# Folding the residual into the weights, spreading the mask with the tensor engine, and redistributing the bias and low-part work

A Trainium2 kernel in raw Bass, reviewed for correctness before it was run.

## The reference

~~~python
import numpy as np
import jax
import jax.numpy as jnp
def _softmax(x, axis=-1):
    return jax.nn.softmax(x, axis=axis)
def _gelu(x):
    return jax.nn.gelu(x, approximate=True)
def _silu(x):
    return jax.nn.silu(x)
def _sigmoid(x):
    return jax.nn.sigmoid(x)
def _layernorm(x, axis=-1, eps=1e-05):
    m = jnp.mean(x, axis=axis, keepdims=True)
    v = jnp.var(x, axis=axis, keepdims=True)
    return (x - m) / jnp.sqrt(v + eps)
def _scatter_add(tgt, idx, src, axis=0):
    return tgt.at[idx].add(src)
def _segment_sum(src, seg, n):
    return jax.ops.segment_sum(src, seg, n)
kernel_name = 'mk_cond_resid_d1_seqx_r4_7cbe75'
def setup_inputs(seed: int=0):
    np.random.seed(seed)
    _w = jnp.asarray
    def _rec_inputs():
        import jax
        import jax.numpy as jnp
        _rk = jax.random.key(seed)
        x = 7.22e-05 + 1 * jax.random.normal(jax.random.fold_in(_rk, 1), (32, 256, 256), jnp.float32)
        _lenS = 256 - jax.random.randint(jax.random.fold_in(_rk, 7), (32,), 0, max(1, 256 // 4) + 1, jnp.int32)
        _lenS2 = 256 - jax.random.randint(jax.random.fold_in(_rk, 8), (32,), 0, max(1, 256 // 4) + 1, jnp.int32)
        cond_8 = jax.random.uniform(jax.random.fold_in(_rk, 11), (32, 8), jnp.float32, 0.0, 0.999837)
        return (x, cond_8)
    x, cond_8 = _rec_inputs()
    def _L0_cond_setup():
        import jax, jax.numpy as jnp
        import numpy as np
        key = jax.random.key(seed)
        k1, k2, k3, k4, k5 = jax.random.split(key, 5)
        B, N, T, O, G = (32, 64, 256, 256, 8)
        x = jax.random.normal(k1, (B, N, T), dtype=jnp.float32)
        y = jax.random.uniform(k2, (B, G), dtype=jnp.float32)
        weight = jax.random.normal(k3, (G, O, T), dtype=jnp.float32) * (1.0 / np.sqrt(T))
        mask = jax.random.uniform(k4, (O, T), dtype=jnp.float32)
        bias = jax.random.normal(k5, (O,), dtype=jnp.float32)
        return {'x': x, 'y': y, 'weight': weight, 'mask': mask, 'bias': bias}
    _L0_cond_all = _L0_cond_setup()
    _L0_cond_in = {k: v for k, v in _L0_cond_all.items() if k in ('weight', 'mask', 'bias')}
    del _L0_cond_all
    return {'x': x, 'cond_8': cond_8, 'L0_cond_weight': _L0_cond_in['weight'], 'L0_cond_mask': _L0_cond_in['mask'], 'L0_cond_bias': _L0_cond_in['bias']}
def reference(x, cond_8, L0_cond_weight, L0_cond_mask, L0_cond_bias):
    import jax
    import jax.numpy as jnp
    def _L0_cond_ref(x, y, weight, mask, bias):
        import jax, jax.numpy as jnp
        import numpy as np
        masked_w = weight * mask[None, :, :]
        w_bot = jnp.einsum('bg,got->bot', y, masked_w)
        return jnp.einsum('bnt,bot->bno', x, w_bot) + bias
    x = x + _L0_cond_ref(x, cond_8, L0_cond_weight, L0_cond_mask, L0_cond_bias)
    return x
_drawn_inputs = setup_inputs
def setup_inputs(seed=0):
    import zlib
    import numpy as np
    out = dict(_drawn_inputs(seed))
    spreads = {}
    factors = {}
    for name, (base, spread) in spreads.items():
        noise = np.random.default_rng([zlib.crc32(name.encode()), seed]).standard_normal(out[name].shape)
        drawn = base * np.exp(spread * noise) if base else spread * noise
        out[name] = jnp.asarray(drawn.astype(out[name].dtype))
    for name, factor in factors.items():
        out[name] = (out[name] * factor).astype(out[name].dtype)
    return out
~~~

## The kernel before

This version passed the check below.

~~~python
from contextlib import ExitStack
import concourse.bass as bass
from concourse import mybir
P = 128
F32 = mybir.dt.float32
F32R = mybir.dt.float32r
ALU = mybir.AluOpType
ACT = mybir.ActivationFunctionType
AX_XY = mybir.AxisListType.XY
BANK = 512
TILES = 4
XS = 8
OS = 4
TS = 4
WS = 4
QU = 4
WARM = 7
LOW = 5
def conditional_residual(nc, x, cond, weight, mask, bias, out):
    B, N, T = x.shape
    G, O, _ = weight.shape
    R = P // G
    RT = R // TILES
    ROWS = P // TILES
    KC = T // P
    J = N // P
    PAIRS = B // 2
    CHUNKS = O // (R * QU)
    UNITS = CHUNKS * KC
    PAIR = 2 * J * T
    RUNS = KC * CHUNKS * TILES * QU
    BY_DVE = RUNS * LOW // 8
    assert O == N == T and QU * B * R == 2 * PAIR == 4 * BANK and J * O == BANK
    assert QU * T == PAIR and CHUNKS <= OS and RUNS * 2 * RT == PAIR == 2 * KC * O
    x_dram = x.rearrange("(i b) (p j) t -> i p b (j t)", b=2, j=J)
    out_dram = out.rearrange("(i b) (p j) o -> i p b (j o)", b=2, j=J)
    weight_dram = weight.rearrange("g (c r q) t -> c r g (q t)", r=R, q=QU)
    mask_dram = mask.rearrange("(c r q) t -> c r (q t)", r=R, q=QU)
    with ExitStack() as ctx:
        def sb(name, shape, dt=F32):
            return ctx.enter_context(nc.sbuf_tensor(name, shape, dt))
        def psum(name, shape):
            return ctx.enter_context(nc.psum_tensor(name, shape, F32))
        def sem(name):
            return ctx.enter_context(nc.semaphore(name))
        w_raw = sb("w_raw", [P, RUNS, B, RT])
        w_hi = sb("w_hi", [P, WS, 2, KC * O], F32R)
        w_lo = sb("w_lo", [P, WS, 2, KC * O], F32R)
        weights = sb("weights", [P, CHUNKS, PAIR])
        y = sb("y", [P, B, RT])
        x_ring = sb("x_ring", [P, XS, PAIR])
        out_ring = sb("out_ring", [P, OS, PAIR])
        xt_hi = sb("xt_hi", [P, TS, KC, 2, J, P], F32R)
        xt_lo = sb("xt_lo", [P, TS, KC, 2, J, P], F32R)
        bias_rows = sb("bias_rows", [P, O])
        ident = sb("ident", [P, P])
        cond_rows = sb("cond_rows", [B, G])
        cond_wide = sb("cond_wide", [B, R, G])
        diag = sb("diag", [P, RT])
        slots = psum("slots", [P, 4, PAIR])
        def transposes(i):
            return slots[:, 2 * (i % 2) + 1, :]
        def products(i):
            return slots[:, 2 * (i % 2), :]
        yt_psum = slots[:, 3, 0:B]
        cond_loaded = sem("cond_loaded")
        bias_loaded = sem("bias_loaded")
        ident_zeroed = sem("ident_zeroed")
        ident_ready = sem("ident_ready")
        cond_widened = sem("cond_widened")
        yt_ready = sem("yt_ready")
        diag_ready = sem("diag_ready")
        y_ready = sem("y_ready")
        first_loaded = [sem(f"first_loaded{h}") for h in range(2)]
        chunk_loaded = [sem(f"chunk_loaded{c}") for c in range(1, CHUNKS)]
        first_masked = sem("first_masked")
        chunk_masked = sem("chunk_masked")
        unit_ready = sem("unit_ready")
        raw_by_act = sem("raw_by_act")
        raw_by_dve = sem("raw_by_dve")
        w_hi_ready = sem("w_hi_ready")
        w_lo_by_dve = sem("w_lo_by_dve")
        w_lo_by_pool = sem("w_lo_by_pool")
        x_loaded = [sem(f"x_loaded{s}") for s in range(XS)]
        stored = [sem(f"stored{s}") for s in range(OS)]
        transposed = sem("transposed")
        xt_hi_ready = sem("xt_hi_ready")
        xt_lo_ready = sem("xt_lo_ready")
        x_biased = sem("x_biased")
        products_ready = sem("products_ready")
        half_ready = sem("half_ready")
        half_done = sem("half_done")
        evacuated = sem("evacuated")
        block = ctx.enter_context(nc.Block())
        HALF = PAIR // 2
        def runs(lo, hi, pair):
            s = pair % WS
            raw = w_raw[:, lo:hi, 2 * pair:2 * pair + 2, :]
            parts = [w[:, s].rearrange("p b (m r) -> p m b r", r=RT)[:, lo:hi] for w in (w_hi, w_lo)]
            return raw, parts[0], parts[1]
        def low_weights(engine, queue, i, lo, hi, done):
            queue.wait_ge(w_hi_ready, i + 1)
            raw, high, low = runs(lo, hi, i)
            engine.tensor_tensor(low, raw, high.bitcast(F32), ALU.subtract).then_inc(done, 1)
        @block.sync
        def _(sp):
            def load_pair(i):
                sp.dma_start(x_ring[:, i % XS, :].rearrange("p (b f) -> p b f", b=2),
                             x_dram[i]).then_inc(x_loaded[i % XS], 16)
            sp.dma_start(cond_rows[:], cond).then_inc(cond_loaded, 16)
            for h in range(2):
                cols = slice(h * HALF, (h + 1) * HALF)
                sp.dma_start(weights[:, 0, cols], weight_dram[0, :, :, cols]).then_inc(first_loaded[h], 16)
            for c in range(1, CHUNKS):
                sp.dma_start(weights[:, c, :], weight_dram[c]).then_inc(chunk_loaded[c - 1], 16)
            load_pair(0)
            sp.dma_start(bias_rows[:], bias.rearrange("(a o) -> a o", a=1).broadcast_to([P, O])).then_inc(bias_loaded, 16)
            for i in range(1, XS):
                load_pair(i)
            for i in range(XS, PAIRS):
                sp.wait_ge(x_biased, i - XS + 1)
                load_pair(i)
            for s in range(OS):
                sp.wait_ge(stored[s], 16 * (PAIRS // OS + (s == OS - 1)))
        @block.gpsimd
        def _(pool):
            nc.gpsimd.memset(ident[:], 0.0).then_inc(ident_zeroed, 1)
            pool.wait_ge(ident_zeroed, 1)
            nc.gpsimd.affine_select(out=ident[:], in_=ident[:], compare_op=ALU.not_equal, fill=1.0, base=0,
                                    pattern=[[-1, P]], channel_multiplier=1).then_inc(ident_ready, 1)
            for c in range(1, CHUNKS):
                pool.wait_ge(chunk_loaded[c - 1], 32)
                nc.gpsimd.tensor_tensor(weights[:, c, :], weights[:, c, :], out_ring[:, c, :],
                                        ALU.mult).then_inc(chunk_masked, 1)
            for i in range(PAIRS):
                if i >= WS:
                    pool.wait_ge(products_ready, i - WS + 1)
                low_weights(nc.gpsimd, pool, i, BY_DVE, RUNS, w_lo_by_pool)
                if i == 0:
                    pool.wait_ge(bias_loaded, 16)
                    pool.wait_ge(first_masked, 2)
                    pool.wait_ge(chunk_masked, CHUNKS - 1)
                pool.wait_ge(transposed, i + 1)
                if i >= OS:
                    pool.wait_ge(stored[i % OS], 16 * (i // OS))
                rows = x_ring[:, i % XS, :].rearrange("p (a o) -> p a o", o=O)
                biased = out_ring[:, i % OS, :].rearrange("p (a o) -> p a o", o=O)
                nc.gpsimd.tensor_tensor(biased, rows, bias_rows[:].unsqueeze(1).broadcast_to([P, 2 * J, O]),
                                        ALU.add).then_inc(x_biased, 1)
        @block.tensor
        def _(pe):
            def transpose_pair(i):
                if i < 2:
                    pe.wait_ge(raw_by_dve, UNITS - 1 + i)
                else:
                    pe.wait_ge(xt_lo_ready, i - 1)
                pe.wait_ge(x_loaded[i % XS], 16 * (i // XS + 1))
                src = x_ring[:, i % XS, :].rearrange("p (b j t) -> p b j t", b=2, j=J)
                dst = transposes(i).rearrange("p (k b j n) -> p k b j n", k=KC, b=2, j=J)
                for k in range(KC):
                    for b in range(2):
                        for j in range(J):
                            last = nc.tensor.transpose(dst[:, k, b, j, :], src[:, b, j, k * P:(k + 1) * P], ident[:])
                last.then_inc(transposed, 1)
            def weigh_unit(u):
                c, k = u // KC, u % KC
                whole = slots[:, 2 * (u % 2):2 * (u % 2) + 2, :].rearrange("p s f -> p (s f)")
                if u >= 2:
                    pe.wait_ge(raw_by_act, u - 1)
                    pe.wait_ge(raw_by_dve, u - 1)
                if c > 0 and k == 0:
                    pe.wait_ge(chunk_masked, c)
                for q in range(QU):
                    if c == 0 and k == 0 and q % 2 == 0:
                        pe.wait_ge(first_masked, q // 2 + 1)
                    for i in range(TILES):
                        rows = slice(i * ROWS, (i + 1) * ROWS)
                        at = (i * QU + q) * B * RT
                        last = nc.tensor.matmul(whole[:, at:at + B * RT],
                                                weights[rows, c, q * T + k * P:q * T + (k + 1) * P],
                                                y[rows].rearrange("p b r -> p (b r)"), start=True, stop=True)
                        if q == QU - 1 and (i + 1) % (TILES // 2) == 0:
                            last.then_inc(unit_ready, 1)
            def multiply_pair(i):
                pe.wait_ge(xt_lo_ready, i + 1)
                pe.wait_ge(w_lo_by_dve, i + 1)
                pe.wait_ge(w_lo_by_pool, i + 1)
                if i >= 2:
                    pe.wait_ge(evacuated, i - 1)
                for b in range(2):
                    for j in range(J):
                        dst = products(i)[:, (b * J + j) * O:(b * J + j + 1) * O]
                        for k in range(KC):
                            high, low = xt_hi[:, i % TS, k, b, j, :], xt_lo[:, i % TS, k, b, j, :]
                            wh, wl = (w[:, i % WS, b, k * O:(k + 1) * O] for w in (w_hi, w_lo))
                            nc.tensor.matmul(dst, high, wh, start=(k == 0), stop=False)
                            nc.tensor.matmul(dst, high, wl, start=False, stop=False)
                            last = nc.tensor.matmul(dst, low, wh, start=False, stop=(k == KC - 1))
                    if b == 0 and i == PAIRS - 1:
                        last.then_inc(half_ready, 1)
                last.then_inc(products_ready, 1)
            pe.wait_ge(ident_ready, 1)
            pe.wait_ge(cond_widened, 1)
            nc.tensor.transpose(yt_psum, cond_wide[:].rearrange("b r g -> b (r g)"),
                                ident[0:B, 0:B]).then_inc(yt_ready, 1)
            for _ in range(WARM):
                nc.tensor.matmul(slots[:, 0, 0:P], ident[:], ident[:], start=True, stop=True)
            pe.wait_ge(y_ready, 1)
            for u in range(UNITS):
                weigh_unit(u)
            transpose_pair(0)
            transpose_pair(1)
            multiply_pair(0)
            transpose_pair(2)
            transpose_pair(3)
            for i in range(1, PAIRS):
                multiply_pair(i)
                if i + 3 < PAIRS:
                    transpose_pair(i + 3)
        @block.scalar
        def _(act):
            for h in range(2):
                cols = slice(h * HALF, (h + 1) * HALF)
                act.dma_start(out_ring[:, 0, cols], mask_dram[0, :, cols].unsqueeze(1).broadcast_to([R, G, HALF])
                              ).then_inc(first_loaded[h], 16)
            for c in range(1, CHUNKS):
                act.dma_start(out_ring[:, c, :], mask_dram[c].unsqueeze(1).broadcast_to([R, G, PAIR])
                              ).then_inc(chunk_loaded[c - 1], 16)
            def high_pair(i):
                act.wait_ge(transposed, i + 1)
                if i >= TS:
                    act.wait_ge(products_ready, i - TS + 1)
                nc.scalar.copy(xt_hi[:, i % TS].rearrange("p k b j n -> p (k b j n)"),
                               transposes(i)).then_inc(xt_hi_ready, 1)
            def high_weights(i):
                if i == 0:
                    act.wait_ge(raw_by_act, UNITS)
                    act.wait_ge(raw_by_dve, UNITS)
                if i >= WS:
                    act.wait_ge(products_ready, i - WS + 1)
                raw, high, _ = runs(0, RUNS, i)
                nc.scalar.copy(high, raw).then_inc(w_hi_ready, 1)
            def store_pair(i):
                act.wait_ge(evacuated, i + 1)
                act.dma_start(out_dram[i], out_ring[:, i % OS, :].rearrange("p (b f) -> p b f", b=2)
                              ).then_inc(stored[i % OS], 16)
            for u in range(UNITS):
                act.wait_ge(unit_ready, 2 * u + 1)
                at = (u % KC) * CHUNKS + u // KC
                nc.scalar.copy(w_raw[:].rearrange("p m b r -> p (m b r)")[:, 2 * at * PAIR:(2 * at + 1) * PAIR],
                               slots[:, 2 * (u % 2), :]).then_inc(raw_by_act, 1)
            high_pair(0)
            high_weights(0)
            high_pair(1)
            high_weights(1)
            high_weights(2)
            for i in range(PAIRS - 1):
                if i == 0:
                    high_pair(2)
                if i + 3 < PAIRS:
                    high_pair(i + 3)
                    high_weights(i + 3)
                store_pair(i)
            for b, (done, count) in enumerate(((half_done, 1), (evacuated, PAIRS))):
                act.wait_ge(done, count)
                act.dma_start(out_dram[PAIRS - 1, :, b, :], out_ring[:, OS - 1, b * J * O:(b + 1) * J * O]
                              ).then_inc(stored[OS - 1], 16)
        @block.vector
        def _(dve):
            dve.wait_ge(cond_loaded, 16)
            nc.vector.tensor_copy(cond_wide[:], cond_rows[:].unsqueeze(1).broadcast_to([B, R, G])).then_inc(cond_widened, 1)
            dve.wait_ge(ident_ready, 1)
            nc.vector.tensor_reduce(diag[:], ident[:].rearrange("p (h r g) -> p r h g", h=TILES, r=RT), axis=AX_XY,
                                    op=ALU.add).then_inc(diag_ready, 1)
            dve.wait_ge(diag_ready, 1)
            dve.wait_ge(yt_ready, 1)
            nc.vector.tensor_tensor(y[:], yt_psum.unsqueeze(2).broadcast_to([P, B, RT]),
                                    diag[:].unsqueeze(1).broadcast_to([P, B, RT]), ALU.mult).then_inc(y_ready, 1)
            for h in range(2):
                dve.wait_ge(first_loaded[h], 32)
                cols = slice(h * HALF, (h + 1) * HALF)
                nc.vector.tensor_tensor(weights[:, 0, cols], weights[:, 0, cols], out_ring[:, 0, cols],
                                        ALU.mult).then_inc(first_masked, 1)
            def low_pair(i):
                dve.wait_ge(xt_hi_ready, i + 1)
                high, low = (xt[:, i % TS].rearrange("p k b j n -> p (k b j n)") for xt in (xt_hi, xt_lo))
                nc.vector.tensor_tensor(low, transposes(i), high.bitcast(F32),
                                        ALU.subtract).then_inc(xt_lo_ready, 1)
            def finish(i, lo, hi, done):
                cols = slice(lo * J * O, hi * J * O)
                result = out_ring[:, i % OS, cols].rearrange("p (a r q) -> p a r q", r=RT, q=QU)
                nc.vector.tensor_tensor(result, products(i)[:, cols].rearrange("p (a q r) -> p a r q", r=RT, q=QU),
                                        result, ALU.add).then_inc(done, 1)
            for u in range(UNITS):
                dve.wait_ge(unit_ready, 2 * u + 2)
                at = (u % KC) * CHUNKS + u // KC
                nc.vector.tensor_copy(w_raw[:].rearrange("p m b r -> p (m b r)")[:, (2 * at + 1) * PAIR:(2 * at + 2) * PAIR],
                                      slots[:, 2 * (u % 2) + 1, :]).then_inc(raw_by_dve, 1)
            low_pair(0)
            low_weights(nc.vector, dve, 0, 0, BY_DVE, w_lo_by_dve)
            low_pair(1)
            low_weights(nc.vector, dve, 1, 0, BY_DVE, w_lo_by_dve)
            low_weights(nc.vector, dve, 2, 0, BY_DVE, w_lo_by_dve)
            for i in range(PAIRS - 1):
                dve.wait_ge(products_ready, i + 1)
                dve.wait_ge(x_biased, i + 1)
                finish(i, 0, 2, evacuated)
                if i == 0:
                    low_pair(2)
                if i + 3 < PAIRS:
                    low_pair(i + 3)
                    low_weights(nc.vector, dve, i + 3, 0, BY_DVE, w_lo_by_dve)
            dve.wait_ge(x_biased, PAIRS)
            dve.wait_ge(half_ready, 1)
            finish(PAIRS - 1, 0, 1, half_done)
            dve.wait_ge(products_ready, PAIRS)
            finish(PAIRS - 1, 1, 2, evacuated)
_INS = ["x", "cond_8", "L0_cond_weight", "L0_cond_mask", "L0_cond_bias"]
def kernel(**inputs):
    import numpy as np
    import concourse.bacc as bacc
    from concourse.bass_utils import run_bass_kernel_spmd
    nc = bacc.Bacc("TRN2", target_bir_lowering=False, num_devices=1)
    arrays, args = {}, []
    for name in _INS:
        a = np.ascontiguousarray(inputs[name])
        arrays[f"in_{name}"] = a
        args.append(nc.dram_tensor(f"in_{name}", a.shape, mybir.dt.from_np(a.dtype), kind="ExternalInput").ap())
    shape = inputs["x"].shape
    out = nc.dram_tensor("out", shape, F32, kind="ExternalOutput").ap()
    conditional_residual(nc, *args, out)
    result = run_bass_kernel_spmd(nc, [arrays], core_ids=[0])
    return result.results[0]["out"]
~~~

## The change

The kernel computes x + x·Wᵀ + bias with per-batch weights, in split float32r precision. The change adds an identity to the combined weights in PSUM, using one-hot bf16 matmuls, so the residual comes out of the main product and x is read only by the transposes. The mask is loaded once, compactly, and spread over partitions by 0/1 matmuls. The bias is widened once, and GpSimd now makes the low weight halves of every pair after the first.

~~~diff
--- before.py
+++ after.py
@@ -3,40 +3,42 @@
 from concourse import mybir
 P = 128
 F32 = mybir.dt.float32
 F32R = mybir.dt.float32r
+BF16 = mybir.dt.bfloat16
 ALU = mybir.AluOpType
 ACT = mybir.ActivationFunctionType
+AX_X = mybir.AxisListType.X
 AX_XY = mybir.AxisListType.XY
 BANK = 512
 TILES = 4
+ROWS = P // TILES
 XS = 8
 OS = 4
 TS = 4
 WS = 4
 QU = 4
-WARM = 7
-LOW = 5
+WARM = 2
 def conditional_residual(nc, x, cond, weight, mask, bias, out):
     B, N, T = x.shape
     G, O, _ = weight.shape
     R = P // G
     RT = R // TILES
-    ROWS = P // TILES
     KC = T // P
     J = N // P
     PAIRS = B // 2
     CHUNKS = O // (R * QU)
     UNITS = CHUNKS * KC
     PAIR = 2 * J * T
-    RUNS = KC * CHUNKS * TILES * QU
-    BY_DVE = RUNS * LOW // 8
+    RUNS = UNITS * TILES * QU
+    SPAN = O // CHUNKS
     assert O == N == T and QU * B * R == 2 * PAIR == 4 * BANK and J * O == BANK
-    assert QU * T == PAIR and CHUNKS <= OS and RUNS * 2 * RT == PAIR == 2 * KC * O
+    assert QU * T == PAIR and CHUNKS == OS == TILES == 4 and RUNS * 2 * RT == PAIR == 2 * KC * O
+    assert KC == 2 and SPAN * 2 == P and QU * RT * 2 == ROWS and QU * B * RT == BANK
     x_dram = x.rearrange("(i b) (p j) t -> i p b (j t)", b=2, j=J)
     out_dram = out.rearrange("(i b) (p j) o -> i p b (j o)", b=2, j=J)
     weight_dram = weight.rearrange("g (c r q) t -> c r g (q t)", r=R, q=QU)
-    mask_dram = mask.rearrange("(c r q) t -> c r (q t)", r=R, q=QU)
+    mask_dram = mask.rearrange("(p d) t -> p (d t)", d=2)
     with ExitStack() as ctx:
         def sb(name, shape, dt=F32):
             return ctx.enter_context(nc.sbuf_tensor(name, shape, dt))
         def psum(name, shape):
@@ -46,15 +48,21 @@
         w_raw = sb("w_raw", [P, RUNS, B, RT])
         w_hi = sb("w_hi", [P, WS, 2, KC * O], F32R)
         w_lo = sb("w_lo", [P, WS, 2, KC * O], F32R)
         weights = sb("weights", [P, CHUNKS, PAIR])
+        mask_rows = sb("mask_rows", [P, 2 * T])
         y = sb("y", [P, B, RT])
         x_ring = sb("x_ring", [P, XS, PAIR])
         out_ring = sb("out_ring", [P, OS, PAIR])
         xt_hi = sb("xt_hi", [P, TS, KC, 2, J, P], F32R)
         xt_lo = sb("xt_lo", [P, TS, KC, 2, J, P], F32R)
         bias_rows = sb("bias_rows", [P, O])
+        bias_wide = sb("bias_wide", [P, 2 * J, O])
         ident = sb("ident", [P, P])
+        spread = sb("spread", [P, 2, R, G])
+        one_at = sb("one_at", [P, SPAN + P], BF16)
+        one_of = sb("one_of", [P, QU, B, RT], BF16)
+        firsts = sb("firsts", [P, ROWS])
         cond_rows = sb("cond_rows", [B, G])
         cond_wide = sb("cond_wide", [B, R, G])
         diag = sb("diag", [P, RT])
         slots = psum("slots", [P, 4, PAIR])
@@ -63,46 +71,51 @@
         def products(i):
             return slots[:, 2 * (i % 2), :]
         yt_psum = slots[:, 3, 0:B]
         cond_loaded = sem("cond_loaded")
+        mask_loaded = sem("mask_loaded")
         bias_loaded = sem("bias_loaded")
+        bias_widened = sem("bias_widened")
         ident_zeroed = sem("ident_zeroed")
         ident_ready = sem("ident_ready")
+        firsts_ready = sem("firsts_ready")
+        spread_ready = sem("spread_ready")
+        one_zeroed = sem("one_zeroed")
+        one_ready = sem("one_ready")
         cond_widened = sem("cond_widened")
         yt_ready = sem("yt_ready")
         diag_ready = sem("diag_ready")
         y_ready = sem("y_ready")
         first_loaded = [sem(f"first_loaded{h}") for h in range(2)]
         chunk_loaded = [sem(f"chunk_loaded{c}") for c in range(1, CHUNKS)]
-        first_masked = sem("first_masked")
-        chunk_masked = sem("chunk_masked")
+        mask_spread = sem("mask_spread")
+        mask_by_act = sem("mask_by_act")
+        mask_by_dve = sem("mask_by_dve")
+        masked_by_dve = sem("masked_by_dve")
+        masked_by_pool = sem("masked_by_pool")
         unit_ready = sem("unit_ready")
         raw_by_act = sem("raw_by_act")
         raw_by_dve = sem("raw_by_dve")
         w_hi_ready = sem("w_hi_ready")
-        w_lo_by_dve = sem("w_lo_by_dve")
-        w_lo_by_pool = sem("w_lo_by_pool")
+        w_lo_first = sem("w_lo_first")
+        w_lo_ready = sem("w_lo_ready")
         x_loaded = [sem(f"x_loaded{s}") for s in range(XS)]
         stored = [sem(f"stored{s}") for s in range(OS)]
         transposed = sem("transposed")
         xt_hi_ready = sem("xt_hi_ready")
         xt_lo_ready = sem("xt_lo_ready")
-        x_biased = sem("x_biased")
         products_ready = sem("products_ready")
         half_ready = sem("half_ready")
         half_done = sem("half_done")
         evacuated = sem("evacuated")
         block = ctx.enter_context(nc.Block())
         HALF = PAIR // 2
-        def runs(lo, hi, pair):
-            s = pair % WS
-            raw = w_raw[:, lo:hi, 2 * pair:2 * pair + 2, :]
-            parts = [w[:, s].rearrange("p b (m r) -> p m b r", r=RT)[:, lo:hi] for w in (w_hi, w_lo)]
-            return raw, parts[0], parts[1]
-        def low_weights(engine, queue, i, lo, hi, done):
-            queue.wait_ge(w_hi_ready, i + 1)
-            raw, high, low = runs(lo, hi, i)
-            engine.tensor_tensor(low, raw, high.bitcast(F32), ALU.subtract).then_inc(done, 1)
+        def raw_slot(u, s):
+            flat = w_raw[:].rearrange("p m b r -> p (m b r)")
+            return flat[:, (2 * u + s) * PAIR:(2 * u + s + 1) * PAIR]
+        def parts(i):
+            high, low = (w[:, i % WS].rearrange("p b (m r) -> p m b r", r=RT) for w in (w_hi, w_lo))
+            return w_raw[:, :, 2 * i:2 * i + 2, :], high, low
         @block.sync
         def _(sp):
             def load_pair(i):
                 sp.dma_start(x_ring[:, i % XS, :].rearrange("p (b f) -> p b f", b=2),
@@ -113,13 +126,14 @@
                 sp.dma_start(weights[:, 0, cols], weight_dram[0, :, :, cols]).then_inc(first_loaded[h], 16)
             for c in range(1, CHUNKS):
                 sp.dma_start(weights[:, c, :], weight_dram[c]).then_inc(chunk_loaded[c - 1], 16)
             load_pair(0)
+            load_pair(1)
             sp.dma_start(bias_rows[:], bias.rearrange("(a o) -> a o", a=1).broadcast_to([P, O])).then_inc(bias_loaded, 16)
-            for i in range(1, XS):
+            for i in range(2, XS):
                 load_pair(i)
             for i in range(XS, PAIRS):
-                sp.wait_ge(x_biased, i - XS + 1)
+                sp.wait_ge(transposed, i - XS + 1)
                 load_pair(i)
             for s in range(OS):
                 sp.wait_ge(stored[s], 16 * (PAIRS // OS + (s == OS - 1)))
         @block.gpsimd
@@ -127,27 +141,30 @@
             nc.gpsimd.memset(ident[:], 0.0).then_inc(ident_zeroed, 1)
             pool.wait_ge(ident_zeroed, 1)
             nc.gpsimd.affine_select(out=ident[:], in_=ident[:], compare_op=ALU.not_equal, fill=1.0, base=0,
                                     pattern=[[-1, P]], channel_multiplier=1).then_inc(ident_ready, 1)
-            for c in range(1, CHUNKS):
-                pool.wait_ge(chunk_loaded[c - 1], 32)
-                nc.gpsimd.tensor_tensor(weights[:, c, :], weights[:, c, :], out_ring[:, c, :],
-                                        ALU.mult).then_inc(chunk_masked, 1)
-            for i in range(PAIRS):
-                if i >= WS:
-                    pool.wait_ge(products_ready, i - WS + 1)
-                low_weights(nc.gpsimd, pool, i, BY_DVE, RUNS, w_lo_by_pool)
-                if i == 0:
-                    pool.wait_ge(bias_loaded, 16)
-                    pool.wait_ge(first_masked, 2)
-                    pool.wait_ge(chunk_masked, CHUNKS - 1)
-                pool.wait_ge(transposed, i + 1)
-                if i >= OS:
-                    pool.wait_ge(stored[i % OS], 16 * (i // OS))
-                rows = x_ring[:, i % XS, :].rearrange("p (a o) -> p a o", o=O)
-                biased = out_ring[:, i % OS, :].rearrange("p (a o) -> p a o", o=O)
-                nc.gpsimd.tensor_tensor(biased, rows, bias_rows[:].unsqueeze(1).broadcast_to([P, 2 * J, O]),
-                                        ALU.add).then_inc(x_biased, 1)
+            nc.gpsimd.memset(one_at[:], 0.0).then_inc(one_zeroed, 1)
+            pool.wait_ge(ident_ready, 1)
+            pool.wait_ge(one_zeroed, 1)
+            nc.gpsimd.tensor_copy(
+                one_at[:, SPAN:2 * SPAN].rearrange("p (i r q) -> p i r q", i=TILES, q=QU),
+                ident[:].rearrange("p (i f) -> p i f", i=TILES)[:, :, 0:QU * RT].rearrange("p i (q r) -> p i r q", r=RT),
+            ).then_inc(one_ready, 1)
+            pool.wait_ge(firsts_ready, 1)
+            nc.gpsimd.tensor_copy(
+                one_of[:], firsts[:, 0:QU * RT].rearrange("p (q r) -> p q r", r=RT).unsqueeze(2).broadcast_to([P, QU, B, RT]),
+            ).then_inc(one_ready, 1)
+            pool.wait_ge(chunk_loaded[1], 16)
+            pool.wait_ge(mask_by_dve, 1)
+            nc.gpsimd.tensor_tensor(weights[:, 2, :], weights[:, 2, :], out_ring[:, 2, :],
+                                    ALU.mult).then_inc(masked_by_pool, 1)
+            pool.wait_ge(bias_loaded, 16)
+            nc.gpsimd.tensor_copy(bias_wide[:], bias_rows[:].unsqueeze(1).broadcast_to([P, 2 * J, O])
+                                  ).then_inc(bias_widened, 1)
+            for i in range(1, PAIRS):
+                pool.wait_ge(w_hi_ready, i + 1)
+                raw, high, low = parts(i)
+                nc.gpsimd.tensor_tensor(low, raw, high.bitcast(F32), ALU.subtract).then_inc(w_lo_ready, 1)
         @block.tensor
         def _(pe):
             def transpose_pair(i):
                 if i < 2:
@@ -161,39 +178,73 @@
                     for b in range(2):
                         for j in range(J):
                             last = nc.tensor.transpose(dst[:, k, b, j, :], src[:, b, j, k * P:(k + 1) * P], ident[:])
                 last.then_inc(transposed, 1)
+            def spread_masks():
+                pe.wait_ge(mask_loaded, 16)
+                pe.wait_ge(spread_ready, 1)
+                for d in range(2):
+                    for c in range(CHUNKS):
+                        rows = slice(c * ROWS, (c + 1) * ROWS)
+                        last = nc.tensor.matmul(slots[:, c, d * BANK:(d + 1) * BANK],
+                                                spread[rows, d].rearrange("p r g -> p (r g)"),
+                                                mask_rows[rows, :], start=True, stop=True)
+                        if d == 1:
+                            last.then_inc(mask_spread, 1)
             def weigh_unit(u):
                 c, k = u // KC, u % KC
                 whole = slots[:, 2 * (u % 2):2 * (u % 2) + 2, :].rearrange("p s f -> p (s f)")
+                diagonal = k == c * KC // CHUNKS
+                if u == 0:
+                    pe.wait_ge(mask_by_act, 1)
+                if u == 1:
+                    pe.wait_ge(mask_by_act, 2)
+                    pe.wait_ge(mask_by_dve, 1)
                 if u >= 2:
                     pe.wait_ge(raw_by_act, u - 1)
                     pe.wait_ge(raw_by_dve, u - 1)
-                if c > 0 and k == 0:
-                    pe.wait_ge(chunk_masked, c)
+                if k == 0:
+                    if c == 0:
+                        pe.wait_ge(masked_by_dve, 2)
+                    elif c == 1:
+                        pe.wait_ge(masked_by_dve, 3)
+                    elif c == 2:
+                        pe.wait_ge(masked_by_pool, 1)
+                    else:
+                        pe.wait_ge(masked_by_dve, 4)
+                if diagonal:
+                    if u == 0:
+                        pe.wait_ge(one_ready, 2)
+                    at = SPAN * (1 - c % 2)
+                    for i in range(TILES):
+                        rows = slice(i * ROWS, (i + 1) * ROWS)
+                        nc.tensor.matmul(whole[:, i * BANK:(i + 1) * BANK], one_at[rows, at:at + P],
+                                         one_of[rows].rearrange("p q b r -> p (q b r)"), start=True, stop=False)
                 for q in range(QU):
-                    if c == 0 and k == 0 and q % 2 == 0:
-                        pe.wait_ge(first_masked, q // 2 + 1)
                     for i in range(TILES):
                         rows = slice(i * ROWS, (i + 1) * ROWS)
                         at = (i * QU + q) * B * RT
                         last = nc.tensor.matmul(whole[:, at:at + B * RT],
                                                 weights[rows, c, q * T + k * P:q * T + (k + 1) * P],
-                                                y[rows].rearrange("p b r -> p (b r)"), start=True, stop=True)
-                        if q == QU - 1 and (i + 1) % (TILES // 2) == 0:
+                                                y[rows].rearrange("p b r -> p (b r)"), start=not diagonal,
+                                                stop=not diagonal or q == QU - 1)
+                        if q == QU - 1 and i % 2 == 1:
                             last.then_inc(unit_ready, 1)
             def multiply_pair(i):
                 pe.wait_ge(xt_lo_ready, i + 1)
-                pe.wait_ge(w_lo_by_dve, i + 1)
-                pe.wait_ge(w_lo_by_pool, i + 1)
+                if i == 0:
+                    pe.wait_ge(w_lo_first, 1)
+                else:
+                    pe.wait_ge(w_lo_ready, i)
                 if i >= 2:
                     pe.wait_ge(evacuated, i - 1)
                 for b in range(2):
                     for j in range(J):
                         dst = products(i)[:, (b * J + j) * O:(b * J + j + 1) * O]
                         for k in range(KC):
                             high, low = xt_hi[:, i % TS, k, b, j, :], xt_lo[:, i % TS, k, b, j, :]
-                            wh, wl = (w[:, i % WS, b, k * O:(k + 1) * O] for w in (w_hi, w_lo))
+                            wh, wl = (w[:, i % WS, b].rearrange("p (c k f) -> p k c f", k=KC, f=SPAN)[:, k]
+                                      for w in (w_hi, w_lo))
                             nc.tensor.matmul(dst, high, wh, start=(k == 0), stop=False)
                             nc.tensor.matmul(dst, high, wl, start=False, stop=False)
                             last = nc.tensor.matmul(dst, low, wh, start=False, stop=(k == KC - 1))
                     if b == 0 and i == PAIRS - 1:
@@ -205,8 +256,9 @@
                                 ident[0:B, 0:B]).then_inc(yt_ready, 1)
             for _ in range(WARM):
                 nc.tensor.matmul(slots[:, 0, 0:P], ident[:], ident[:], start=True, stop=True)
             pe.wait_ge(y_ready, 1)
+            spread_masks()
             for u in range(UNITS):
                 weigh_unit(u)
             transpose_pair(0)
             transpose_pair(1)
@@ -218,15 +270,9 @@
                 if i + 3 < PAIRS:
                     transpose_pair(i + 3)
         @block.scalar
         def _(act):
-            for h in range(2):
-                cols = slice(h * HALF, (h + 1) * HALF)
-                act.dma_start(out_ring[:, 0, cols], mask_dram[0, :, cols].unsqueeze(1).broadcast_to([R, G, HALF])
-                              ).then_inc(first_loaded[h], 16)
-            for c in range(1, CHUNKS):
-                act.dma_start(out_ring[:, c, :], mask_dram[c].unsqueeze(1).broadcast_to([R, G, PAIR])
-                              ).then_inc(chunk_loaded[c - 1], 16)
+            act.dma_start(mask_rows[:], mask_dram).then_inc(mask_loaded, 16)
             def high_pair(i):
                 act.wait_ge(transposed, i + 1)
                 if i >= TS:
                     act.wait_ge(products_ready, i - TS + 1)
@@ -237,19 +283,20 @@
                     act.wait_ge(raw_by_act, UNITS)
                     act.wait_ge(raw_by_dve, UNITS)
                 if i >= WS:
                     act.wait_ge(products_ready, i - WS + 1)
-                raw, high, _ = runs(0, RUNS, i)
+                raw, high, _ = parts(i)
                 nc.scalar.copy(high, raw).then_inc(w_hi_ready, 1)
             def store_pair(i):
                 act.wait_ge(evacuated, i + 1)
                 act.dma_start(out_dram[i], out_ring[:, i % OS, :].rearrange("p (b f) -> p b f", b=2)
                               ).then_inc(stored[i % OS], 16)
+            for c in (1, 3):
+                act.wait_ge(mask_spread, c + 1)
+                nc.scalar.copy(out_ring[:, c, :], slots[:, c, :]).then_inc(mask_by_act, 1)
             for u in range(UNITS):
                 act.wait_ge(unit_ready, 2 * u + 1)
-                at = (u % KC) * CHUNKS + u // KC
-                nc.scalar.copy(w_raw[:].rearrange("p m b r -> p (m b r)")[:, 2 * at * PAIR:(2 * at + 1) * PAIR],
-                               slots[:, 2 * (u % 2), :]).then_inc(raw_by_act, 1)
+                nc.scalar.copy(raw_slot(u, 0), slots[:, 2 * (u % 2), :]).then_inc(raw_by_act, 1)
             high_pair(0)
             high_weights(0)
             high_pair(1)
             high_weights(1)
@@ -269,49 +316,65 @@
         def _(dve):
             dve.wait_ge(cond_loaded, 16)
             nc.vector.tensor_copy(cond_wide[:], cond_rows[:].unsqueeze(1).broadcast_to([B, R, G])).then_inc(cond_widened, 1)
             dve.wait_ge(ident_ready, 1)
-            nc.vector.tensor_reduce(diag[:], ident[:].rearrange("p (h r g) -> p r h g", h=TILES, r=RT), axis=AX_XY,
+            nc.vector.tensor_reduce(diag[:], ident[:].rearrange("p (i r g) -> p r i g", i=TILES, r=RT), axis=AX_XY,
                                     op=ALU.add).then_inc(diag_ready, 1)
+            nc.vector.tensor_reduce(firsts[:], ident[:].rearrange("p (i f) -> p f i", i=TILES), axis=AX_X,
+                                    op=ALU.add).then_inc(firsts_ready, 1)
+            dve.wait_ge(firsts_ready, 1)
+            nc.vector.tensor_copy(spread[:], firsts[:].rearrange("p (r d) -> p d r", d=2).unsqueeze(3)
+                                  .broadcast_to([P, 2, R, G])).then_inc(spread_ready, 1)
             dve.wait_ge(diag_ready, 1)
             dve.wait_ge(yt_ready, 1)
             nc.vector.tensor_tensor(y[:], yt_psum.unsqueeze(2).broadcast_to([P, B, RT]),
                                     diag[:].unsqueeze(1).broadcast_to([P, B, RT]), ALU.mult).then_inc(y_ready, 1)
+            dve.wait_ge(mask_spread, 3)
+            nc.vector.tensor_copy(out_ring[:, 2, :], slots[:, 2, :]).then_inc(mask_by_dve, 1)
             for h in range(2):
-                dve.wait_ge(first_loaded[h], 32)
+                dve.wait_ge(first_loaded[h], 16)
                 cols = slice(h * HALF, (h + 1) * HALF)
-                nc.vector.tensor_tensor(weights[:, 0, cols], weights[:, 0, cols], out_ring[:, 0, cols],
-                                        ALU.mult).then_inc(first_masked, 1)
+                nc.vector.tensor_tensor(weights[:, 0, cols], weights[:, 0, cols], slots[:, 0, cols],
+                                        ALU.mult).then_inc(masked_by_dve, 1)
+            def mask_chunk(c):
+                dve.wait_ge(chunk_loaded[c - 1], 16)
+                dve.wait_ge(mask_by_act, (c + 1) // 2)
+                nc.vector.tensor_tensor(weights[:, c, :], weights[:, c, :], out_ring[:, c, :],
+                                        ALU.mult).then_inc(masked_by_dve, 1)
             def low_pair(i):
                 dve.wait_ge(xt_hi_ready, i + 1)
                 high, low = (xt[:, i % TS].rearrange("p k b j n -> p (k b j n)") for xt in (xt_hi, xt_lo))
                 nc.vector.tensor_tensor(low, transposes(i), high.bitcast(F32),
                                         ALU.subtract).then_inc(xt_lo_ready, 1)
             def finish(i, lo, hi, done):
                 cols = slice(lo * J * O, hi * J * O)
+                if i >= OS:
+                    dve.wait_ge(stored[i % OS], 16 * (i // OS))
                 result = out_ring[:, i % OS, cols].rearrange("p (a r q) -> p a r q", r=RT, q=QU)
+                offset = bias_wide[:].rearrange("p a o -> p (a o)")[:, cols].rearrange("p (a r q) -> p a r q", r=RT, q=QU)
                 nc.vector.tensor_tensor(result, products(i)[:, cols].rearrange("p (a q r) -> p a r q", r=RT, q=QU),
-                                        result, ALU.add).then_inc(done, 1)
+                                        offset, ALU.add).then_inc(done, 1)
             for u in range(UNITS):
+                if u == 1:
+                    mask_chunk(1)
+                if u == 4:
+                    mask_chunk(3)
                 dve.wait_ge(unit_ready, 2 * u + 2)
-                at = (u % KC) * CHUNKS + u // KC
-                nc.vector.tensor_copy(w_raw[:].rearrange("p m b r -> p (m b r)")[:, (2 * at + 1) * PAIR:(2 * at + 2) * PAIR],
-                                      slots[:, 2 * (u % 2) + 1, :]).then_inc(raw_by_dve, 1)
+                nc.vector.tensor_copy(raw_slot(u, 1), slots[:, 2 * (u % 2) + 1, :]).then_inc(raw_by_dve, 1)
             low_pair(0)
-            low_weights(nc.vector, dve, 0, 0, BY_DVE, w_lo_by_dve)
+            dve.wait_ge(w_hi_ready, 1)
+            raw, high, low = parts(0)
+            nc.vector.tensor_tensor(low, raw, high.bitcast(F32), ALU.subtract).then_inc(w_lo_first, 1)
             low_pair(1)
-            low_weights(nc.vector, dve, 1, 0, BY_DVE, w_lo_by_dve)
-            low_weights(nc.vector, dve, 2, 0, BY_DVE, w_lo_by_dve)
+            dve.wait_ge(bias_widened, 1)
+            dve.wait_ge(masked_by_pool, 1)
             for i in range(PAIRS - 1):
                 dve.wait_ge(products_ready, i + 1)
-                dve.wait_ge(x_biased, i + 1)
                 finish(i, 0, 2, evacuated)
                 if i == 0:
                     low_pair(2)
                 if i + 3 < PAIRS:
                     low_pair(i + 3)
-                    low_weights(nc.vector, dve, i + 3, 0, BY_DVE, w_lo_by_dve)
-            dve.wait_ge(x_biased, PAIRS)
             dve.wait_ge(half_ready, 1)
             finish(PAIRS - 1, 0, 1, half_done)
             dve.wait_ge(products_ready, PAIRS)
             finish(PAIRS - 1, 1, 2, evacuated)
~~~

## The check

The check is the build for the chip, then a run in the instruction-level simulator with its race detector on. The run must end, and the outputs must be finite and agree with the reference within bounds. The ways it can end:

A. it passes
B. a data race: two accesses to the same memory (SBUF, PSUM or DRAM) that nothing orders, a PSUM bank conflict among them
C. a semaphore race: a wait that different increments can meet, or an increment or clear that is not ordered with a wait and can change what the wait sees
D. deadlock or hang: instructions wait on each other for ever, whether the build finds the cycle, the simulator stops, or the run times out
E. NaN or inf turns up in an output or on the way
F. wrong values: finite, but they differ from the reference by more than the check allows
G. a read of memory that was never written or still holds another tile's data, or an access out of bounds
H. the build refuses the kernel: no space, an operand or instruction that the hardware rules do not allow, or a check of the builder such as low-precision accumulation
I. the chip stops the program with an error

## The review, before the run

Sizes: R=16, RT=4, CHUNKS=4, UNITS=8, PAIR=1024, SPAN=64, PAIRS=16. SBUF sums to 207,920 bytes per partition against about 212,992 usable. PSUM is exactly full, as before.

**Mask spread.** `firsts[p,f]` is 1 where p%32=f, so `spread[p,d,r,g]` is 1 where p%32=2r+d. Row group c gives `slots[:, c, d*512+d'*256+t]` = mask[64c+4r+2d+d', t]. That matches the weights layout with q=2d+d'. The loop runs d outside c, and the increment sits on d=1, so `mask_spread` ≥ c+1 covers both banks of chunk c. The overwrite of `yt_psum` in slot 3 follows `pe.wait_ge(y_ready, 1)`.

**Release of the mask banks.**
- Unit 0 writes slots 0 and 1. It waits for `mask_by_act` 1 (slot 1) and `masked_by_dve` 2 (slot 0, both halves).
- Unit 1 writes slots 2 and 3. It waits for `mask_by_act` 2 and `mask_by_dve` 1.
- Later units wait for `raw_by_act` and `raw_by_dve` at u-1.
- Chunk 1 needs `masked_by_dve` 3, issued before the u=1 copy. Chunk 3 needs 4, issued before the u=4 copy. Chunk 2 needs `masked_by_pool` 1.
- The load waits dropped from 32 to 16, matching one DMA per semaphore.

**Identity.** `one_at` has a one at row 32i+4q+r, column 64+16i+4r+q. `one_of` selects p%32=4q+r. With `at = SPAN * (1 - c % 2)` the one lands at t=(c%2)·64+16i+4r+q. That is o=t for the diagonal units 0, 2, 5 and 7. `one_at` is zeroed, waited on and then filled; PE waits for `one_ready` 2.

**PSUM accumulation.** The one-hot matmul starts all 512 columns of bank i. Four 128-column matmuls with `start=False` then add to those columns. No other start touches that bank in between. Row tile i always writes bank i. Only q=3 carries `stop`; the Trainium skill's PSUM page says the last flag has no effect on the chip. A stricter group check in the simulator is the main doubt.

**Weight layout.** `raw_slot` gives m=(2c+k)·16+4i+q, so the w columns are c·128+k·64+(i,q,r). The view `"p (c k f) -> p k c f"` at k gives 256 columns in (c,i,q,r) order, which `finish` permutes as before. This operand is `[128,4,64]` against a 256-column output; element counts agree. A shape check would be the second doubt.

**w_lo reuse.** GpSimd lost its explicit `products_ready` wait. It waits for `w_hi_ready` ≥ i+1, and ACT makes that increment only after `products_ready` ≥ i-3. PE's reads of pair i-4 are therefore finished. `w_lo_ready` starts with pair 1, and PE waits for value i, so the numbers match. Pair 0 uses `w_lo_first`.

**out_ring.** Slot 2's GpSimd read is closed by `dve.wait_ge(masked_by_pool, 1)`. Slots 1 and 3 are read by DVE, ahead of its own `finish` through PE. Slot 0 holds no mask. `finish` waits for `stored[i % OS]` at 16·(i//OS). For pair 15 that is 48, from pairs 3, 7 and 11. The repeated wait for the second half is already met. The final SP count of 80 is 48+32.

**x_ring.** PE is now the only reader. `sp.wait_ge(transposed, i - XS + 1)` frees the slot after the pair's last transpose.

**Progress.** DVE's `firsts` needs only GpSimd's identity. GpSimd's `one_of` precedes its long waits. `finish(4)` needs store 0, which ACT issues in its first trip. No cycle was found. `unit_ready` still rises twice per unit.

**Numerics.** The mask passes through exact 0/1 products. The residual now goes through the high/low split, where the dropped low·low term is tiny. All newly allocated tiles are written in full before they are read.

Least trusted: the diagonal branch of `weigh_unit`, where a 512-column start is continued and stopped by 128-column pieces.

A 79%, B 4%, C 2%, D 2%, E 1%, F 3%, G 2%, H 6%, I 1%

Forecast: A

## The result

The version passed the check. It also gave the right result on a Trainium2 chip.

## Why

No earlier try and no run with a part left out is shown. The evidence is the earlier version's pass, one passing check of this version, its one right result on a chip, and the code. Every broken variant below is reasoned and not run.

**Identity in PSUM.** In a diagonal unit the matmul of `one_at` with `one_of` starts all 512 columns of one bank. The four 128-column matmuls that follow use `start=not diagonal`, so they add. The Trainium skill's PSUM page says a starting matmul clears the written-bits of the whole 2 KiB bank, and one without it adds where the bit is set. Had `start=True` stayed on those pieces, on the chip each would have overwritten its own columns and the residual would have been lost (not run).

**Place of the ones.** `diagonal = k == c * KC // CHUNKS` picks k=0 for chunks 0 and 1, and k=1 for chunks 2 and 3. These are units 0, 2, 5 and 7. `at = SPAN * (1 - c % 2)` puts the one at t = 64·(c%2) + 16i + 4r + q within the 128 rows, which is where o equals t. Dropping the `1 -` would swap the halves and add the wrong x columns (not run).

**Row tiles and banks.** In `weigh_unit`, row tile i writes only bank i of its group of four. In `spread_masks`, each of the eight matmuls has its own bank. The PSUM page says two row tiles writing one bank and quadrant at once collide, so this separation matters on the chip.

**Mask banks used again.** Unit 0 overwrites slots 0 and 1. It first waits `pe.wait_ge(mask_by_act, 1)`, for ACT's copy of slot 1, and `pe.wait_ge(masked_by_dve, 2)`, for both DVE multiplies that read slot 0. Unit 1 overwrites slots 2 and 3 after `mask_by_act` 2 and `mask_by_dve` 1. Waiting for only one of the two slot-0 multiplies would let PE write while DVE still reads (not run).

**Mask order.** `firsts[:].rearrange("p (r d) -> p d r", d=2)` selects mask row 64c + 4r + 2d + d'. This is the q = 2d + d' order of `weight_dram`. Swapping r and d would multiply weights by other rows of the mask.

**Low weights.** GpSimd no longer waits for `products_ready`. It waits `pool.wait_ge(w_hi_ready, i + 1)`, and from pair 4 on ACT makes that increment only after `act.wait_ge(products_ready, i - WS + 1)`. PE has then finished with the slot. GpSimd starts at pair 1, so PE waits `w_lo_ready` for i, not i + 1. With i + 1, the last pair would wait for 16 when only 15 increments come (not run).

**Output ring.** `finish` now writes `out_ring` without reading it, after `dve.wait_ge(stored[i % OS], 16 * (i // OS))`. For pair 15 that is 48, given by pairs 3, 7 and 11. GpSimd's mask read of slot 2 is ordered before DVE's writes by `dve.wait_ge(masked_by_pool, 1)`, and also through PE, whose unit 4 waits for the same semaphore.

**x ring.** The bias add no longer reads x, so PE's transposes are its only readers. `sp.wait_ge(transposed, i - XS + 1)` is enough to free a slot.

**Vector operands.** The slot-0 mask multiply and `finish` each take one PSUM input and one from SBUF, within the limit of one.

**Not settled.** The error margin left, the size of the rounding change from sending the residual through the split product, and the gain in time are not shown.

## On a chip

A simulator pass alone leaves open whether the chip's written-bits accumulate as the simulator models them, and whether the chip meets bank collisions beyond the PSUM bank conflicts that the check looks for; the PSUM skill page describes both hazards. Here the version also gave the right result on a Trainium2 chip, which answers this for that run as far as its outputs show. Behaviour over many runs, and speed, rest on nothing shown.

## The review in hindsight

The forecast was right. Two steps checked the diagonal branch, which the review trusted least. The first worked out the column of the one in `one_at` against `at = SPAN * (1 - c % 2)` and got o=t for units 0, 2, 5 and 7. The second matched the single 512-column start with "Four 128-column matmuls with `start=False` then add to those columns." The removed GpSimd wait was also followed through ACT rather than taken as missing.

The two stated doubts, a stricter group check in the simulator and the `[128,4,64]` operand shape, did not come true.

One step went further than its support. "The mask passes through exact 0/1 products" assumes that an fp32 matmul by 0 and 1 returns its operand bit for bit, and nothing cited there says so. The result shows only agreement within the bounds. For `out_ring` slot 2 the review rightly named DVE's wait for `masked_by_pool`; PE's wait also orders that read.

## What to carry to other kernels

When a constant term is folded into a PSUM accumulation, check that one start per bank and 32-partition quadrant comes before the later matmuls, that on the columns it writes it covers every partition that they add to, that nothing else starts in that bank and quadrant until the group ends, and that the constant's index matches the layout the other terms use. When an engine loses a wait, follow its remaining semaphores back and check that an engine ahead of it still makes that wait before the increment. When a loop's first trip moves to another engine, count the increments again from the new first trip.
